# A change to a kernel

A Trainium2 kernel in raw Bass. Each change is traced through the code before it is run; then its result is given, and at the end why.

## The kernel

This version passes the check below. Parts that the changes do not touch are left out, as marked.

~~~python
from contextlib import ExitStack
import concourse.bass as bass
from concourse import mybir
from concourse.alu_op_type import AluOpType as ALU
P = 128
F32 = mybir.dt.float32
BF16 = mybir.dt.bfloat16
I32 = mybir.dt.int32
U32 = mybir.dt.uint32
ACT = mybir.ActivationFunctionType
AX_X = mybir.AxisListType.X
LN_EPS = 1e-5
def adaln_moe_kernel(nc, x, ids, w1, b1, w2, b2, gamma, beta, router_w,
                     expert_gate, expert_up, expert_down, shared_gate, shared_up, shared_down, out):
    B, S, H = x.shape
    L, _, A = w1.shape
    E, _, FF = expert_gate.shape
    K2 = FF // P
    T = B * S
    assert S == P and H == P and K2 == 2
    GROUPS = 2
    GB = B // GROUPS
# ... lines 23 to 29 stand in the diff
    slots_x = nc.dram_tensor("slots_x", (TILES * P, ROW), F32, kind="Internal").ap()
    slots_r = nc.dram_tensor("slots_r", (TILES * P, H), F32, kind="Internal").ap()
    out_rows = out.rearrange("b s h -> (b s) h")
    with ExitStack() as ctx:
        def sb(name, shape, dt=F32):
            return ctx.enter_context(nc.sbuf_tensor(name, shape, dt))
        def sem(name):
            return ctx.enter_context(nc.semaphore(name))
        bank = [ctx.enter_context(nc.psum_tensor(f"bank{i}", [P, 512], F32)) for i in range(8)]
        ident = sb("ident", [P, P])
# ... lines 40 to 49 stand in the diff
        x_tok = sb("x_tok", [P, B, H])
        ids_sb = sb("ids_sb", [L, B], I32)
        w1_all = sb("w1_all", [P, L, A])
        w2_all = sb("w2_all", [A + 1, L, H])
        b1_rows = sb("b1_rows", [L, A])
        gamma_rows = sb("gamma_rows", [L, H])
        beta_rows = sb("beta_rows", [L, H])
        rw_rows = sb("rw_rows", [E, H])
        gu_sh = sb("gu_sh", [P, 2, FF])
        down_sh = sb("down_sh", [P, K2, H])
        gu_ex = sb("gu_ex", [P, E, 2 * FF])
        down_ex = sb("down_ex", [P, E, K2, H])
        lang_hot = sb("lang_hot", [L, B])
        params = sb("params", [P, 3 * B + E])
        w1_sel = sb("w1_sel", [P, B, A])
        xT = sb("xT", [P, B, S])
        hT = sb("hT", [A + 1, B, S])
        stats = sb("stats", [P, B, 6])
        mv = sb("mv", [P, B, 2])
        std = sb("std", [P, B])
        eps = sb("eps", [P, 1])
        rstd = sb("rstd", [P, B])
        z = sb("z", [P, B, H])
        nT = sb("nT", [P, B, S])
        top = sb("top", [P, B])
        half_tanh = sb("half_tanh", [P, B])
        score = sb("score", [P, B])
        is_top = sb("is_top", [P, B, E])
        ranked = sb("ranked", [P, B, E])
# ... lines 79 to 85 stand in the diff
        slot_fix = sb("slot_fix", [P, B])
# ... lines 87 to 94 stand in the diff
        x_rows = sb("x_rows", [P, B, ROW])
        sg = sb("sg", [P, 2, 512])
        hs = sb("hs", [P, K2, T])
        r_rows = sb("r_rows", [P, B, H])
        slot_x = sb("slot_x", [P, TILES, ROW])
        slot_r = sb("slot_r", [P, TILES, H])
# ... lines 101 to 103 left out
        ehT = sb("ehT", [P, 2, K2, P])
        y = sb("y", [P, TILES, H])
        x_in = [sem(f"x_in{i}") for i in range(2)]
        ids_in, b1_in, w1_in, w2_in, par_in = sem("ids_in"), sem("b1_in"), sem("w1_in"), sem("w2_in"), sem("par_in")
        sh_in, gu_in, down_in = sem("sh_in"), sem("gu_in"), sem("down_in")
        pool_const, dve_const = sem("pool_const"), sem("dve_const")
        lang_hot_done, params_ps, params_done = sem("lang_hot_done"), sem("params_ps"), sem("params_done")
        w1_even, w1_odd, xT_ps, xT_done = sem("w1_even"), sem("w1_odd"), sem("xT_ps"), sem("xT_done")
        hT_ps, hT_even, hT_odd, v_ps = sem("hT_ps"), sem("hT_even"), sem("hT_odd"), sem("v_ps")
        stats_done, mv_done, std_done, rstd_done = sem("stats_done"), sem("mv_done"), sem("std_done"), sem("rstd_done")
# ... lines 114 to 120 stand in the diff
        fill_x, fill_r, x_out, r_out = sem("fill_x"), sem("fill_r"), sem("x_out"), sem("r_out")
        sg_ps, su_ps, sg_done, hs_done = sem("sg_ps"), sem("su_ps"), sem("sg_done"), sem("hs_done")
        sd_ps, r_done = sem("sd_ps"), sem("r_done")
        PIECES = [(E, E + 1), (E + 1, E + RARE), (0, 3), (3, E), (E + RARE, TILES)]
        slot_x_in = [sem(f"slot_x_in{i}") for i in range(len(PIECES))]
        slot_r_in = [sem(f"slot_r_in{i}") for i in range(len(PIECES))]
        class Run:
            def __init__(self, name, tiles, lag):
# ... lines 129 to 132 left out
                self.exT_ps, self.exT_done = sem(f"{name}_exT_ps"), sem(f"{name}_exT_done")
                self.gu_ps, self.eg_done, self.eh_done = sem(f"{name}_gu_ps"), sem(f"{name}_eg_done"), sem(f"{name}_eh_done")
                self.ehT_ps, self.ehT_done = sem(f"{name}_ehT_ps"), sem(f"{name}_ehT_done")
                self.y_ps, self.y_copied = sem(f"{name}_y_ps"), sem(f"{name}_y_copied")
                self.y_done, self.y_out = sem(f"{name}_y_done"), sem(f"{name}_y_out")
        rare = Run("rare", list(range(E + RARE, TILES)), lag=2)
# ... lines 139 to 149 stand in the diff
            return bk[0:A, at * S:(at + 1) * S]
        def load_numbers(engine, row, n, high):
            values = []
            for i in range(0, n, 4):
                regs = [engine.alloc_register(f"{row.name}_{k}") for k in range(i, min(i + 4, n))]
                engine.reg_load(regs, row[0:1, i:i + len(regs)])
                values += [engine.snap(r, min_val=0, max_val=high) for r in regs]
# ... lines 157 to 159 left out
        def _(sp):
            xr = x.rearrange("b s h -> s b h")
            sp.dma_start(x_tok[:, 0:GB, :], xr[:, 0:GB, :]).then_inc(x_in[0], 16)
            sp.dma_start(ids_sb[:], ids.rearrange("(a b) -> a b", a=1).to_broadcast([L, B])).then_inc(ids_in, 16)
            sp.dma_start(x_tok[:, GB:B, :], xr[:, GB:B, :]).then_inc(x_in[1], 16)
# ... lines 165 to 167 left out
            sp.dma_start(gamma_rows[:], gamma).then_inc(par_in, 16)
            sp.dma_start(beta_rows[:], beta).then_inc(par_in, 16)
            sp.dma_start(rw_rows[:], router_w).then_inc(par_in, 16)
            sp.dma_start(gu_sh[:, 0, :], shared_gate).then_inc(sh_in, 16)
            sp.dma_start(gu_sh[:, 1, :], shared_up).then_inc(sh_in, 16)
            sp.dma_start(down_sh[:], shared_down.rearrange("(k p) h -> p k h", p=P)).then_inc(sh_in, 16)
            sp.wait_ge(dve_const, 3)
            sp.dma_start(slots_x.rearrange("(j p) w -> p j w", p=P),
                         empty_row[:].unsqueeze(1).to_broadcast([P, TILES, ROW])).then_inc(fill_x, 16)
            sp.dma_start(slots_r.rearrange("(j p) h -> p j h", p=P),
                         empty_row[:, 0:H].unsqueeze(1).to_broadcast([P, TILES, H])).then_inc(fill_r, 16)
# ... lines 179 to 190 left out
        def _(pool):
            nc.gpsimd.memset(ident[:], 0.0).then_inc(pool_const, 1)
            pool.wait_ge(pool_const, 1)
            nc.gpsimd.affine_select(out=ident[:], in_=ident[:], compare_op=ALU.not_equal, fill=1.0, base=0,
                                    pattern=[[-1, P]], channel_multiplier=1).then_inc(pool_const, 1)
            nc.gpsimd.iota(lang_no[:], [[0, 1]], base=0, channel_multiplier=1,
                           allow_small_or_imprecise_dtypes=True).then_inc(pool_const, 1)
            pool.wait_ge(ids_in, 16)
            lang = load_numbers(nc.gpsimd, ids_sb, B, L - 1)
            pool.wait_ge(w1_in, 16)
# ... lines 201 to 225 stand in the diff
                    in_=x_rows[:, b, :], in_offset=None).then_inc(x_out, 16)
            pool.wait_ge(fill_r, 16)
            for b in range(B):
                pool.wait_ge(r_done, b + 1)
                nc.gpsimd.indirect_dma_start(
                    out=slots_r, out_offset=bass.IndirectOffsetOnAxis(ap=slot[:, b:b + 1], axis=0),
                    in_=r_rows[:, b, :], in_offset=None).then_inc(r_out, 16)
            def tiles_out(run):
                for i, tile in enumerate(run.tiles):
                    pool.wait_ge(slot_x_in[piece_of(tile)], 16)
                    pool.wait_ge(run.y_done, i + 1)
                    nc.gpsimd.indirect_dma_start(
                        out=out_rows,
                        out_offset=bass.IndirectOffsetOnAxis(ap=slot_x[:, tile, H:H + 1].bitcast(U32), axis=0),
# ... lines 240 to 248 left out
        def _(pe):
            def keep_warm(n, blocks=4):
                for _ in range(n):
                    nc.tensor.matmul(bank[7][:, 0:blocks * P], warm[:], warm[:].unsqueeze(1).to_broadcast([P, blocks, P]),
                                     start=True, stop=True)
            pe.wait_ge(warm_set, 1)
            keep_warm(8)
            pe.wait_ge(pool_const, 2)
            for g in range(GROUPS):
                pe.wait_ge(x_in[g], 16)
                for b in range(g * GB, (g + 1) * GB):
                    last = nc.tensor.transpose(bank[g][:, (b % GB) * S:(b % GB + 1) * S], x_tok[:, b, :], ident[:])
                last.then_inc(xT_ps, 1)
            lang = load_numbers(nc.tensor, ids_sb, B, L - 1)
            for g in range(GROUPS):
                pe.wait_ge(xT_done, g + 1)
                for b in [*range(g * GB, (g + 1) * GB, 2), *range(g * GB + 1, (g + 1) * GB, 2)]:
                    pe.wait_ge(w1_odd if b % 2 else w1_even, b // 2 + 1)
                    last = nc.tensor.matmul(h_place(b), w1_sel[:, b, :], xT[:, b, :], start=True, stop=True)
                    if b % GB >= GB - 2:
                        last.then_inc(hT_ps, 1)
                if g == 0:
                    pe.wait_ge(b1_in, 16)
                    pe.wait_ge(lang_hot_done, 1)
                    nc.tensor.matmul(bank[0][0:A, 2 * B:3 * B], b1_rows[:], lang_hot[:], start=True, stop=True
                                     ).then_inc(params_ps, 1)
            pe.wait_ge(w2_in, 32)
            pe.wait_ge(dve_const, 1)
            for g in range(GROUPS):
                for b in range(g * GB, (g + 1) * GB):
                    nc.tensor.matmul(bank[4 + g][:, (b % GB) * H:(b % GB + 1) * H], xT[:, b, :], ident[:],
                                     start=(b % GB == 0), stop=False, skip_group_check=True)
                for b in range(g * GB, (g + 1) * GB):
                    pe.wait_ge(hT_odd if b % 2 else hT_even, b // 2 + 1)
                    last = nc.tensor.matmul(bank[4 + g][:, (b % GB) * H:(b % GB + 1) * H], hT[:, b, :],
# ... lines 284 to 306 stand in the diff
                if i >= 2:
                    pe.wait_ge(hs_done, i - 1)
                nc.tensor.matmul(bank[SH_BANKS[k][u]][:, 0:(b - a) * S], gu_sh[:, u, k * P:(k + 1) * P],
# ... lines 310 to 367 stand in the diff
                    shared_up(K2 * (s + 1), 0)
                    shared_up(K2 * (s + 1), 1)
                shared_down(s)
                if s + 1 < len(SEGMENTS):
                    shared_up(K2 * (s + 1) + 1, 0)
                    shared_up(K2 * (s + 1) + 1, 1)
            def expert_tiles(run, expert):
                def turn_x(i):
# ... lines 376 to 378 left out
                    nc.tensor.transpose(bank[EX_X[i % 2]][:, 0:P], slot_x[:, run.tiles[i], 0:H], ident[:]
                                        ).then_inc(run.exT_ps, 1)
                def gate_up(i):
# ... lines 382 to 384 left out
                    if i < run.over:
                        last = nc.tensor.matmul(bank[EX_GU[i % 2]][:], exT[:, i % 2, :],
                                                gu_ex[:, bass.ds(expert[i], 1), :], start=True, stop=True)
                    else:
                        for k in range(2 * K2):
                            last = nc.tensor.matmul(bank[EX_GU[i % 2]][:, k * P:(k + 1) * P],
                                                    gu_ex[:, expert[i], k * P:(k + 1) * P], exT[:, i % 2, :],
                                                    start=True, stop=True)
                    last.then_inc(run.gu_ps, 1)
                def turn_h(i):
# ... lines 395 to 397 left out
                    for k in range(K2):
                        last = nc.tensor.transpose(bank[EX_H[i % 2]][:, k * P:(k + 1) * P],
                                                   eh[:, i % 3, k * P:(k + 1) * P], ident[:])
                    last.then_inc(run.ehT_ps, 1)
                def down(i):
# ... lines 403 to 408 left out
                    for k in range(K2):
                        hidden = ehT[:, i % 2, k, :] if i < run.over else eh[:, i % 3, k * P:(k + 1) * P]
                        last = nc.tensor.matmul(bank[EX_Y[i % 2]][:, 0:H], hidden,
                                                down_ex[:, bass.ds(expert[i], 1), k, :],
                                                start=(k == 0), stop=(k == K2 - 1))
                    last.then_inc(run.y_ps, 1)
                turn_x(0)
                for i in range(run.n + 2):
# ... lines 417 to 419 left out
                        down(i - 2)
                    if i < run.n:
                        gate_up(i)
                    if 0 <= i - 2 < run.over:
# ... lines 424 to 430 stand in the diff
            pe.wait_ge(down_in, 16)
            with nc.tensor.If(rare_in_use(nc.tensor)):
                expert_tiles(rare, expert[RARE:])
                pe.wait_ge(rare.y_copied, rare.n)
            keep_warm(8)
            expert_tiles(main, expert[:RARE] + list(range(E)))
        @block.scalar
        def _(act):
            act.dma_start(w1_all[:], w1.rearrange("l h a -> h l a")).then_inc(w1_in, 16)
            act.wait_ge(warm_set, 2)
            nc.scalar.activation(std[:, 0:1], eps[:], ACT.Sqrt)
            for g in range(GROUPS):
                act.wait_ge(xT_ps, g + 1)
                nc.scalar.activation(xT[:, g * GB:(g + 1) * GB, :], bank[g][:], ACT.Copy).then_inc(xT_done, 1)
            act.wait_ge(params_done, 1)
            for g in range(GROUPS):
                act.wait_ge(hT_ps, 2 * g + 1)
# ... lines 448 to 465 stand in the diff
                if i >= 2:
                    act.wait_ge(hs_done, i - 1)
# ... lines 468 to 481 stand in the diff
                    act.wait_ge(run.exT_ps, i + 1)
                    if i >= 2:
                        act.wait_ge(run.gu_ps, i - 1)
                    nc.scalar.activation(exT[:, i % 2, :], bank[EX_X[i % 2]][:, 0:P], ACT.Copy).then_inc(run.exT_done, 1)
                x_evacuate(0)
                for i in range(run.n):
# ... lines 488 to 492 left out
                    nc.scalar.activation(eg[:, i % 2, :], bank[EX_GU[i % 2]][:, 0:FF], ACT.Silu).then_inc(run.eg_done, 1)
# ... lines 494 to 498 left out
        def _(dve):
            nc.vector.memset(warm[:], 0.0).then_inc(warm_set, 1)
            nc.vector.memset(eps[:], LN_EPS).then_inc(warm_set, 1)
# ... lines 502 to 504 left out
            nc.vector.memset(empty_row[:, H:ROW].bitcast(I32), NO_TOKEN).then_inc(dve_const, 1)
            nc.vector.memset(ones[:], 1.0).then_inc(dve_const, 1)
            dve.wait_ge(ids_in, 16)
            dve.wait_ge(pool_const, 3)
            nc.vector.tensor_scalar(lang_hot[:], ids_sb[:], lang_no[0:L, :], None, ALU.is_equal).then_inc(lang_hot_done, 1)
# ... lines 510 to 513 left out
            dve.wait_ge(params_ps, 1)
            nc.vector.tensor_copy(params[0:A, 2 * B:3 * B], bank[0][0:A, 2 * B:3 * B]).then_inc(params_done, 1)
            dve.wait_ge(params_done, 1)
            for g in range(GROUPS):
                dve.wait_ge(hT_ps, 2 * g + 2)
                for b in range(g * GB + 1, (g + 1) * GB, 2):
                    nc.vector.tensor_scalar(hT[0:A, b, :], h_place(b), params[0:A, 2 * B + b:2 * B + b + 1], 0.0,
                                            ALU.add, ALU.max).then_inc(hT_odd, 1)
            def statistics(g):
                dve.wait_ge(v_ps, g + 1)
                for b in range(g * GB, (g + 1) * GB):
                    nc.vector.bn_stats(stats[:, b, :], bank[4 + g][:, (b % GB) * H:(b % GB + 1) * H]
                                       ).then_inc(stats_done, 1)
# ... lines 527 to 552 stand in the diff
                dve.wait_ge(su_ps, i + 1)
                nc.vector.tensor_tensor(hs[:, k, a * S:b * S], sg[:, i % 2, 0:(b - a) * S],
                                        bank[SH_BANKS[k][1]][:, 0:(b - a) * S], ALU.mult).then_inc(hs_done, 1)
# ... lines 556 to 609 stand in the diff
                residual(s)
            def expert_tiles(run):
                def gated(i):
                    dve.wait_ge(run.eg_done, i + 1)
                    if i >= 3:
                        dve.wait_ge(run.ehT_ps if i - 3 < run.over else run.y_ps, i - 2)
                    nc.vector.tensor_tensor(eh[:, i % 3, :], eg[:, i % 2, :], bank[EX_GU[i % 2]][:, FF:2 * FF],
                                            ALU.mult).then_inc(run.eh_done, 1)
                def y_copy(i):
                    dve.wait_ge(run.y_ps, i + 1)
                    nc.vector.tensor_copy(y[:, run.tiles[i], :], bank[EX_Y[i % 2]][:, 0:H]).then_inc(run.y_copied, 1)
                def add_r(i):
# ... lines 622 to 624 left out
                    nc.vector.tensor_tensor(y[:, tile, :], y[:, tile, :], slot_r[:, tile, :], ALU.add
# ... lines 626 to 664 left out
~~~

## The check

Each version is built for the chip and then run in the instruction-level simulator with its race detector on. The run must end, and the outputs must be finite and agree with the reference within bounds. A version can fail by a data race, a semaphore race, a deadlock, NaN or inf, wrong values, a read of memory that it has not written, or a refusal by the build. The simulator fills memory that was never written with NaN and refuses most reads of bytes that still belong to an earlier tile. The race detector takes semaphore waits and drains, with what follows from them, as order. Queue order serves between TensorE's matmuls and transposes, except in the row-tile case below; on another engine it does not order a compute instruction's write after an earlier compute instruction's read, whatever the distance. It also counts as data races, when nothing orders them, two engines on one PSUM bank and 32-partition quadrant, reads included; two matmuls from different row tiles of one tiling mode into one bank and quadrant; and two Pool instructions in which different Q7 cores both read or both write the same 16 partitions, the cores being counted from each operand's start partition. A wait on an engine's compute instruction covers its earlier compute instructions. Most reads of SBUF or PSUM bytes last written under another tensor's name are refused, padding included.

## Change 1, to the kernel above

~~~diff
--- before.py
+++ after.py
@@ -23,7 +23,10 @@
     OVER = (T - P) // P
     TILES = E + OVER
     RARE = 4
-    COUNT = 2 * E
+    FIRST, KEPT, USED = 0, E, 2 * E
+    AGAIN = 2 * E + 1
+    ALL = AGAIN + E
+    COUNT = ALL + 1
     ROW = H + 1
     SEGMENTS = [(0, 4), (4, B)]
     NO_TOKEN = 4 * T
@@ -40,10 +43,12 @@
         tri = sb("tri", [P, P], BF16)
         ones = sb("ones", [P, P], BF16)
         rev = sb("rev", [P, E])
-        before = sb("before", [E, E + 1], BF16)
-        behind = sb("behind", [1, E + 1], BF16)
+        from_first = sb("from_first", [E, ALL], BF16)
+        from_all = sb("from_all", [E, E + 1], BF16)
+        behind = sb("behind", [1, E], BF16)
         thresholds = sb("thresholds", [E, OVER])
         bounds = sb("bounds", [1, OVER, E - 1])
+        steps = sb("steps", [1, OVER])
         warm = sb("warm", [P, P], BF16)
         lang_no = sb("lang_no", [P, 1])
         empty_row = sb("empty_row", [P, ROW])
@@ -79,7 +84,7 @@
         first = sb("first", [P, B])
         hot = sb("hot", [P, B, E], BF16)
         over_k = sb("over_k", [E, OVER])
-        over_n = sb("over_n", [E, 1], BF16)
+        over_n = sb("over_n", [E, GROUPS], BF16)
         base = sb("base", [P, B])
         place_hot = sb("place_hot", [P, B, E])
         place = sb("place", [P, B])
@@ -87,8 +92,17 @@
         shift_hot = sb("shift_hot", [P, B, E])
         shift = sb("shift", [P, B])
         shifted = sb("shifted", [P, B])
+        table = sb("table", [P, AGAIN])
+        pair_hot = sb("pair_hot", [P, GB, 2, E])
+        pair = sb("pair", [P, GB, 2])
+        beyond = sb("beyond", [P, GB])
+        slot_near = sb("slot_near", [P, GB])
         slot = sb("slot", [P, B], U32)
-        past = sb("past", [1, OVER, E - 1])
+        starts = sb("starts", [1, E])
+        starts_kept = sb("starts_kept", [1, E])
+        past = sb("past", [1, OVER, 2, E - 1])
+        past_sum = sb("past_sum", [1, OVER])
+        own = sb("own", [1, OVER])
         over_ex_f = sb("over_ex_f", [1, OVER])
         over_size = sb("over_size", [1, 1], I32)
         over_ex = sb("over_ex", [1, OVER], I32)
@@ -114,7 +128,8 @@
         z_done, zT_ps = sem("z_done"), sem("zT_ps")
         nT_act, nT_dve = sem("nT_act"), sem("nT_dve")
         logits_ps, top_done, tanh_done, score_done = sem("logits_ps"), sem("top_done"), sem("tanh_done"), sem("score_done")
-        route, hot_done, pos_ps, pos_read = sem("route"), sem("hot_done"), sem("pos_ps"), sem("pos_read")
+        route = [sem(f"route{g}") for g in range(GROUPS)]
+        hot_done, pos_ps, pos_read, table_done = sem("hot_done"), sem("pos_ps"), sem("pos_read"), sem("table_done")
         count_ps, over_n_done, shift_ps, warm_set = sem("count_ps"), sem("over_n_done"), sem("shift_ps"), sem("warm_set")
         slot_done, over_ex_done = sem("slot_done"), sem("over_ex_done")
         n_ps, scaled = sem("n_ps"), sem("scaled")
@@ -139,11 +154,12 @@
         main = Run("main", list(range(E, E + RARE)) + list(range(E)), lag=4)
         def rare_in_use(engine):
             engine.wait_ge(over_ex_done, 2)
-            return engine.value_load(over_size[0:1, 0:1], min_val=-P, max_val=P * (OVER - 1)) > P * (RARE - 1)
+            return engine.value_load(over_size[0:1, 0:1], min_val=0, max_val=P * OVER) > P * RARE
         def piece_of(j):
             return next(i for i, (a, b) in enumerate(PIECES) if a <= j < b)
         EX_X, EX_GU, EX_H, EX_Y = (2, 5), (0, 1), (4, 7), (3, 6)
-        SH_BANKS = [(4, 7), (0, 1)]
+        NUM = (2, 5)
+        SH_BANKS = [(0, 7), (1, 2)]
         def h_place(b):
             bk = bank[(2, 3, 6, 7)[2 * (b // GB) + b % 2]]
             at = (b % GB) // 2
@@ -201,25 +217,42 @@
             for b in range(0, B, 2):
                 nc.gpsimd.tensor_copy(w1_sel[:, b:b + 1, :], w1_all[:, bass.ds(lang[b], 1), :]).then_inc(w1_even, 1)
             nc.gpsimd.memset(tri[:], 1.0).then_inc(pool_const, 1)
-            nc.gpsimd.memset(before[:], float(P)).then_inc(pool_const, 1)
-            pool.wait_ge(pool_const, 5)
+            nc.gpsimd.memset(from_first[:, FIRST:E], float(P)).then_inc(pool_const, 1)
+            nc.gpsimd.memset(from_first[:, KEPT:KEPT + E], 0.0).then_inc(pool_const, 1)
+            nc.gpsimd.memset(from_first[:, USED:USED + 1], float(P)).then_inc(pool_const, 1)
+            nc.gpsimd.memset(from_first[:, AGAIN:ALL], -float(P)).then_inc(pool_const, 1)
+            nc.gpsimd.memset(from_all[:], float(P)).then_inc(pool_const, 1)
+            pool.wait_ge(pool_const, 9)
             nc.gpsimd.affine_select(out=tri[:], in_=tri[:], compare_op=ALU.is_gt, fill=0.0, base=0,
                                     pattern=[[1, P]], channel_multiplier=-1).then_inc(pool_const, 1)
-            nc.gpsimd.affine_select(out=before[:], in_=before[:], compare_op=ALU.is_gt, fill=0.0, base=0,
+            nc.gpsimd.affine_select(out=from_first[:, FIRST:E], in_=from_first[:, FIRST:E], compare_op=ALU.is_gt,
+                                    fill=0.0, base=0, pattern=[[1, E]], channel_multiplier=-1).then_inc(pool_const, 1)
+            nc.gpsimd.affine_select(out=from_first[:, KEPT:KEPT + E], in_=from_first[:, KEPT:KEPT + E],
+                                    compare_op=ALU.not_equal, fill=float(P), base=0, pattern=[[1, E]],
+                                    channel_multiplier=-1).then_inc(pool_const, 1)
+            nc.gpsimd.affine_select(out=from_first[:, AGAIN:ALL], in_=from_first[:, AGAIN:ALL], compare_op=ALU.is_gt,
+                                    fill=float(P), base=0, pattern=[[1, E]], channel_multiplier=-1).then_inc(pool_const, 1)
+            pool.wait_ge(pool_const, 13)
+            nc.gpsimd.affine_select(out=from_first[:, AGAIN:ALL], in_=from_first[:, AGAIN:ALL],
+                                    compare_op=ALU.not_equal, fill=0.0, base=0, pattern=[[1, E]],
+                                    channel_multiplier=-1).then_inc(pool_const, 1)
+            nc.gpsimd.affine_select(out=from_all[:], in_=from_all[:], compare_op=ALU.is_gt, fill=0.0, base=0,
                                     pattern=[[1, E + 1]], channel_multiplier=-1).then_inc(pool_const, 1)
             nc.gpsimd.iota(rev[:], [[-1, E]], base=E, channel_multiplier=0,
                            allow_small_or_imprecise_dtypes=True).then_inc(pool_const, 1)
-            nc.gpsimd.iota(behind[:], [[-P, E + 1]], base=P * (E - 1), channel_multiplier=0,
+            nc.gpsimd.iota(behind[:], [[-P, E]], base=P * (E - 1), channel_multiplier=0,
                            allow_small_or_imprecise_dtypes=True).then_inc(pool_const, 1)
             nc.gpsimd.iota(thresholds[:], [[P, OVER]], base=P, channel_multiplier=0,
                            allow_small_or_imprecise_dtypes=True).then_inc(pool_const, 1)
             nc.gpsimd.iota(bounds[:], [[P, OVER], [-P, E - 1]], base=P * (E - 2), channel_multiplier=0,
                            allow_small_or_imprecise_dtypes=True).then_inc(pool_const, 1)
+            nc.gpsimd.iota(steps[:], [[P, OVER]], base=0, channel_multiplier=0,
+                           allow_small_or_imprecise_dtypes=True).then_inc(pool_const, 1)
             nc.gpsimd.iota(x_rows[:, :, H].bitcast(I32), [[P, B]], base=0, channel_multiplier=1).then_inc(pool_const, 1)
-            pool.wait_ge(pool_const, 12)
+            pool.wait_ge(pool_const, 21)
             pool.wait_ge(fill_x, 16)
-            pool.wait_ge(slot_done, 1)
             for b in range(B):
+                pool.wait_ge(slot_done, b // GB + 1)
                 pool.wait_ge(scaled, b + 1)
                 nc.gpsimd.indirect_dma_start(
                     out=slots_x, out_offset=bass.IndirectOffsetOnAxis(ap=slot[:, b:b + 1], axis=0),
@@ -284,23 +317,25 @@
                                             w2_all[:, bass.ds(lang[b], 1), :], start=False, stop=(b % GB == GB - 1),
                                             skip_group_check=True)
                 last.then_inc(v_ps, 1)
-            pe.wait_ge(par_in, 48)
+                if g == 0:
+                    pe.wait_ge(par_in, 48)
+                    pe.wait_ge(xT_done, 2)
+                    nc.tensor.matmul(bank[1][:, 0:B], gamma_rows[:], lang_hot[:], start=True, stop=True)
+                    nc.tensor.matmul(bank[1][:, B:2 * B], beta_rows[:], lang_hot[:], start=True, stop=True)
+                    nc.tensor.transpose(bank[1][:, 3 * B:3 * B + E], rw_rows[:], ident[0:E, 0:E]).then_inc(params_ps, 1)
+            keep_warm(1)
             pe.wait_ge(params_done, 1)
-            nc.tensor.matmul(bank[1][:, 0:B], gamma_rows[:], lang_hot[:], start=True, stop=True)
-            nc.tensor.matmul(bank[1][:, B:2 * B], beta_rows[:], lang_hot[:], start=True, stop=True)
-            nc.tensor.transpose(bank[1][:, 3 * B:3 * B + E], rw_rows[:], ident[0:E, 0:E]).then_inc(params_ps, 1)
-            keep_warm(8)
             def turn_z(b, at):
                 pe.wait_ge(z_done, b + 1)
                 return nc.tensor.transpose(at, z[:, b, :], ident[:])
-            def router(g):
-                for b in range(g * GB, (g + 1) * GB):
+            def router(first, end):
+                for b in range(first, end):
                     if b in (4, 5):
                         pe.wait_ge(nT_dve, b - 3)
                     else:
                         pe.wait_ge(nT_act, b + 1 if b < 4 else b - 1)
-                    last = nc.tensor.matmul(bank[2][:, b * E:(b + 1) * E], nT[:, b, :], params[:, 3 * B:3 * B + E],
-                                            start=True, stop=True)
+                    last = nc.tensor.matmul(bank[NUM[b // GB]][:, (b % GB) * E:(b % GB + 1) * E], nT[:, b, :],
+                                            params[:, 3 * B:3 * B + E], start=True, stop=True)
                 return last
             def shared_up(i, u):
                 (a, b), k = SEGMENTS[i // K2], i % K2
@@ -310,58 +345,70 @@
                                  nT[:, a:b, :], start=True, stop=True).then_inc(su_ps if u else sg_ps, 1)
             def shared_down(s):
                 pe.wait_ge(hs_done, K2 * (s + 1))
-                pe.wait_ge(scaled, GB)
-                pe.wait_ge(pos_read, 1)
+                pe.wait_ge(scaled, B)
                 for b in range(*SEGMENTS[s]):
                     if b >= 2:
                         pe.wait_ge(r_done, b - 1)
                     for k in range(K2):
-                        last = nc.tensor.matmul(bank[(3, 2)[b % 2]][:, 0:H], hs[:, k, b * S:(b + 1) * S],
+                        last = nc.tensor.matmul(bank[(3, 6)[b % 2]][:, 0:H], hs[:, k, b * S:(b + 1) * S],
                                                 down_sh[:, k, :], start=(k == 0), stop=(k == K2 - 1))
                     last.then_inc(sd_ps, 1)
+            def turn_n(g):
+                for b in range(g * GB, (g + 1) * GB):
+                    last = nc.tensor.transpose(bank[3 + 3 * g][:, (b % GB) * H:(b % GB + 1) * H], nT[:, b, :], ident[:])
+                last.then_inc(n_ps, 1)
+            def count(g):
+                pe.wait_ge(hot_done, g + 1)
+                for b in range(g * GB, (g + 1) * GB):
+                    last = nc.tensor.matmul(bank[4][0:E, COUNT:COUNT + 1], hot[:, b, :], ones[:, 0:1],
+                                            start=False, stop=False, skip_group_check=True)
+                last.then_inc(count_ps, 1)
+            def places(g):
+                at = bank[NUM[g]]
+                nc.tensor.matmul(at[:, 0:GB * E], tri[:], hot[:, g * GB:(g + 1) * GB, :], start=True, stop=False,
+                                 skip_group_check=True)
+                for b in range((g + 1) * GB - 1):
+                    after = max(b + 1, g * GB) - g * GB
+                    last = nc.tensor.matmul(at[:, after * E:GB * E], ones[:],
+                                            hot[:, b:b + 1, :].to_broadcast([P, GB - after, E]),
+                                            start=False, stop=(b == (g + 1) * GB - 2), skip_group_check=True)
+                last.then_inc(pos_ps, 1)
             for b in range(GB):
                 keep_warm(1, 2)
                 last = turn_z(b, bank[0][:, b * S:(b + 1) * S])
             last.then_inc(zT_ps, 1)
+            keep_warm(3)
+            router(0, GB).then_inc(logits_ps, 1)
+            turn_n(0)
             pe.wait_ge(params_done, 2)
             for b in (4, 5):
-                keep_warm(1, 2)
                 last = turn_z(b, bank[1][:, (b - 4) * S:(b - 3) * S])
             last.then_inc(zT_ps, 1)
+            pe.wait_ge(sh_in, 48)
+            shared_up(0, 0)
             for b in (6, 7):
-                keep_warm(1, 2)
                 last = turn_z(b, bank[6][:, (b - 6) * S:(b - 5) * S])
             last.then_inc(zT_ps, 1)
-            keep_warm(1)
-            router(0)
-            keep_warm(1)
-            router(1).then_inc(logits_ps, 1)
-            def turn_n(g):
-                for b in range(g * GB, (g + 1) * GB):
-                    last = nc.tensor.transpose(bank[3 + 3 * g][:, (b % GB) * H:(b % GB + 1) * H], nT[:, b, :], ident[:])
-                last.then_inc(n_ps, 1)
-            turn_n(0)
-            pe.wait_ge(sh_in, 48)
-            shared_up(0, 0)
-            pe.wait_ge(pool_const, 12)
+            pe.wait_ge(pool_const, 21)
             pe.wait_ge(dve_const, 4)
-            pe.wait_ge(hot_done, 1)
-            for b in range(B):
-                last = nc.tensor.matmul(bank[5][0:E, COUNT:COUNT + 1], hot[:, b, :], ones[:, 0:1], start=(b == 0), stop=(b == B - 1))
-            last.then_inc(count_ps, 1)
-            nc.tensor.matmul(bank[2][:, 0:B * E], tri[:], hot[:], start=True, stop=False, skip_group_check=True)
-            for b in range(B - 1):
-                last = nc.tensor.matmul(bank[2][:, (b + 1) * E:B * E], ones[:],
-                                        hot[:, b:b + 1, :].to_broadcast([P, B - 1 - b, E]),
-                                        start=False, stop=(b == B - 2), skip_group_check=True)
-            last.then_inc(pos_ps, 1)
+            nc.tensor.matmul(bank[4][:, FIRST:FIRST + E], ones[0:1, :], behind[:], start=True, stop=False,
+                             skip_group_check=True)
+            count(0)
+            places(0)
+            router(4, 6)
+            pe.wait_ge(over_n_done, 1)
+            nc.tensor.matmul(bank[4][:, 0:ALL], over_n[:, 0:1].to_broadcast([E, P]), from_first[:], start=False, stop=False,
+                             skip_group_check=True).then_inc(shift_ps, 1)
+            router(6, B).then_inc(logits_ps, 1)
+            shared_up(0, 1)
             turn_n(1)
-            pe.wait_ge(over_n_done, 1)
-            nc.tensor.matmul(bank[5][:, 0:E + 1], ones[0:1, :], behind[:], start=True, stop=False)
-            nc.tensor.matmul(bank[5][:, 0:E + 1], over_n[:].to_broadcast([E, P]), before[:],
-                             start=False, stop=True).then_inc(shift_ps, 1)
-            shared_up(0, 1)
+            pe.wait_ge(table_done, 1)
+            count(1)
+            places(1)
             shared_up(1, 0)
+            pe.wait_ge(over_n_done, 2)
+            nc.tensor.matmul(bank[4][:, AGAIN:ALL + 1], over_n[:, 1:2].to_broadcast([E, P]), from_all[:], start=False,
+                             stop=True, skip_group_check=True).then_inc(shift_ps, 1)
             shared_up(1, 1)
             for s in range(len(SEGMENTS)):
                 if s + 1 < len(SEGMENTS):
@@ -424,7 +471,7 @@
                         down(i - 2)
                     if 1 <= i <= run.over:
                         turn_h(i - 1)
-            pe.wait_ge(over_ex_done, 1)
+            pe.wait_ge(over_ex_done, 2)
             expert = load_numbers(nc.tensor, over_ex, OVER, E - 1)
             pe.wait_ge(r_done, B)
             pe.wait_ge(gu_in, 32)
@@ -448,18 +495,19 @@
                 for b in range(g * GB, (g + 1) * GB, 2):
                     nc.scalar.activation(hT[0:A, b, :], h_place(b), ACT.Relu,
                                          bias=params[0:A, 2 * B + b:2 * B + b + 1]).then_inc(hT_even, 1)
-            for g in range(GROUPS):
+            def deviation(g):
                 act.wait_ge(mv_done, (g + 1) * GB)
                 nc.scalar.activation(std[:, g * GB:(g + 1) * GB], mv[:, g * GB:(g + 1) * GB, 1], ACT.Sqrt, bias=eps[:]
                                      ).then_inc(std_done, 1)
-            act.wait_ge(std_done, GROUPS)
-            nc.scalar.activation(half_tanh[:, 0:1], eps[:], ACT.Silu)
-            act.wait_ge(params_done, 2)
-            for b in (0, 1, 2, 3, 6, 7):
+            def affine(b):
                 act.wait_ge(zT_ps, 1 if b < GB else 3)
                 at = bank[0][:, b * S:(b + 1) * S] if b < GB else bank[6][:, (b - 6) * S:(b - 5) * S]
                 nc.scalar.activation(nT[:, b, :], at, ACT.Identity,
                                      scale=params[:, b:b + 1], bias=params[:, B + b:B + b + 1]).then_inc(nT_act, 1)
+            def half_tanhs(g):
+                act.wait_ge(top_done, g + 1)
+                nc.scalar.activation(half_tanh[:, g * GB:(g + 1) * GB], top[:, g * GB:(g + 1) * GB], ACT.Tanh, scale=0.5
+                                     ).then_inc(tanh_done, 1)
             def gate_silu(i):
                 n = (SEGMENTS[i // K2][1] - SEGMENTS[i // K2][0]) * S
                 act.wait_ge(sg_ps, i + 1)
@@ -468,14 +516,26 @@
                 nc.scalar.activation(sg[:, i % 2, 0:n], bank[SH_BANKS[i % K2][0]][:, 0:n], ACT.Silu).then_inc(sg_done, 1)
             def scale_rows(b):
                 act.wait_ge(n_ps, b // GB + 1)
+                act.wait_ge(score_done, b // GB + 1)
                 nc.scalar.activation(x_rows[:, b, 0:H], bank[3 + 3 * (b // GB)][:, (b % GB) * H:(b % GB + 1) * H],
                                      ACT.Copy, scale=score[:, b:b + 1]).then_inc(scaled, 1)
-            act.wait_ge(top_done, 1)
-            nc.scalar.activation(half_tanh[:], top[:], ACT.Tanh, scale=0.5).then_inc(tanh_done, 1)
-            act.wait_ge(score_done, 1)
-            for b in range(B):
+            deviation(0)
+            act.wait_ge(params_done, 2)
+            for b in range(GB):
+                affine(b)
+            deviation(1)
+            act.wait_ge(std_done, GROUPS)
+            nc.scalar.activation(half_tanh[:, B - 1:B], eps[:], ACT.Silu)
+            half_tanhs(0)
+            for b in (6, 7):
+                affine(b)
+            for b in range(GB):
                 scale_rows(b)
-            for i in range(K2 * len(SEGMENTS)):
+            gate_silu(0)
+            half_tanhs(1)
+            for b in range(GB, B):
+                scale_rows(b)
+            for i in range(1, K2 * len(SEGMENTS)):
                 gate_silu(i)
             def expert_tiles(run):
                 def x_evacuate(i):
@@ -527,26 +587,27 @@
                 for b in range(g * GB, (g + 1) * GB):
                     dve.wait_ge(stats_done, b + 1)
                     nc.vector.bn_aggr(mv[:, b, :], stats[:, b, :]).then_inc(mv_done, 1)
-            def normalize(g):
+            def deviation(g):
                 dve.wait_ge(std_done, g + 1)
                 nc.vector.reciprocal(rstd[:, g * GB:(g + 1) * GB], std[:, g * GB:(g + 1) * GB]).then_inc(rstd_done, 1)
-                dve.wait_ge(rstd_done, g + 1)
-                for b in range(g * GB, (g + 1) * GB):
-                    nc.vector.tensor_scalar(z[:, b, :], bank[4 + g][:, (b % GB) * H:(b % GB + 1) * H],
-                                            mv[:, b, 0:1], rstd[:, b:b + 1], ALU.subtract, ALU.mult).then_inc(z_done, 1)
+            def normalize(b):
+                dve.wait_ge(rstd_done, b // GB + 1)
+                nc.vector.tensor_scalar(z[:, b, :], bank[4 + b // GB][:, (b % GB) * H:(b % GB + 1) * H],
+                                        mv[:, b, 0:1], rstd[:, b:b + 1], ALU.subtract, ALU.mult).then_inc(z_done, 1)
+            def affine(b):
+                dve.wait_ge(zT_ps, 2)
+                nc.vector.tensor_scalar(nT[:, b, :], bank[1][:, (b - 4) * S:(b - 3) * S],
+                                        params[:, b:b + 1], params[:, B + b:B + b + 1], ALU.mult, ALU.add
+                                        ).then_inc(nT_dve, 1)
             statistics(0)
-            statistics(1)
-            normalize(0)
             dve.wait_ge(params_ps, 2)
             nc.vector.tensor_copy(params[:, 0:2 * B], bank[1][:, 0:2 * B])
             nc.vector.tensor_copy(params[:, 3 * B:3 * B + E], bank[1][:, 3 * B:3 * B + E]).then_inc(params_done, 1)
-            normalize(1)
-            dve.wait_ge(params_done, 2)
-            dve.wait_ge(zT_ps, 2)
-            for b in (4, 5):
-                nc.vector.tensor_scalar(nT[:, b, :], bank[1][:, (b - 4) * S:(b - 3) * S],
-                                        params[:, b:b + 1], params[:, B + b:B + b + 1], ALU.mult, ALU.add
-                                        ).then_inc(nT_dve, 1)
+            deviation(0)
+            for b in range(GB):
+                normalize(b)
+            statistics(1)
+            deviation(1)
             def shared_hidden(i):
                 (a, b), k = SEGMENTS[i // K2], i % K2
                 dve.wait_ge(sg_done, i + 1)
@@ -556,54 +617,140 @@
             def residual(s):
                 for b in range(*SEGMENTS[s]):
                     dve.wait_ge(sd_ps, b + 1)
-                    nc.vector.tensor_tensor(r_rows[:, b, :], bank[(3, 2)[b % 2]][:, 0:H], x_tok[:, b, :], ALU.add
+                    nc.vector.tensor_tensor(r_rows[:, b, :], bank[(3, 6)[b % 2]][:, 0:H], x_tok[:, b, :], ALU.add
                                             ).then_inc(r_done, 1)
-            dve.wait_ge(logits_ps, 1)
-            dve.wait_ge(pool_const, 12)
-            logits = bank[2][:, 0:B * E].rearrange("p (b e) -> p b e", b=B)
-            nc.vector.tensor_reduce(top[:], logits, AX_X, ALU.max).then_inc(top_done, 1)
-            dve.wait_ge(top_done, 1)
-            nc.vector.tensor_tensor(is_top[:], logits, top[:].unsqueeze(2).to_broadcast([P, B, E]),
-                                    ALU.is_equal).then_inc(route, 1)
-            dve.wait_ge(route, 1)
-            nc.vector.tensor_tensor(ranked[:], is_top[:], rev[:].unsqueeze(1).to_broadcast([P, B, E]),
-                                    ALU.mult).then_inc(route, 1)
-            dve.wait_ge(tanh_done, 1)
-            nc.vector.tensor_scalar(score[:], half_tanh[:], 0.5, 0.5, ALU.mult, ALU.add).then_inc(score_done, 1)
-            dve.wait_ge(route, 2)
-            nc.vector.tensor_reduce(first[:], ranked[:], AX_X, ALU.max).then_inc(route, 1)
-            dve.wait_ge(route, 3)
-            nc.vector.tensor_tensor(hot[:], ranked[:], first[:].unsqueeze(2).to_broadcast([P, B, E]),
-                                    ALU.is_equal).then_inc(hot_done, 1)
-            nc.vector.tensor_scalar(base[:], first[:], -float(P), float(P * E), ALU.mult, ALU.add).then_inc(route, 1)
-            dve.wait_ge(count_ps, 1)
-            nc.vector.tensor_scalar(over_k[:], thresholds[:], bank[5][0:E, COUNT:COUNT + 1], None, ALU.is_lt, ALU.add,
-                                    accum_out=over_n[:]).then_inc(over_n_done, 1)
-            dve.wait_ge(pos_ps, 1)
-            dve.wait_ge(hot_done, 1)
-            before_me = bank[2][:, 0:B * E].rearrange("p (b e) -> p b e", b=B)
-            nc.vector.tensor_tensor(place_hot[:], before_me, hot[:], ALU.mult).then_inc(pos_read, 1)
-            dve.wait_ge(pos_read, 1)
-            nc.vector.tensor_reduce(place[:], place_hot[:], AX_X, ALU.add).then_inc(route, 1)
-            dve.wait_ge(route, 5)
-            nc.vector.tensor_tensor(slot_fix[:], place[:], base[:], ALU.add).then_inc(route, 1)
-            dve.wait_ge(shift_ps, 1)
-            nc.vector.tensor_tensor(shift_hot[:], hot[:], bank[5][:, 0:E].unsqueeze(1).to_broadcast([P, B, E]),
-                                    ALU.mult).then_inc(route, 1)
-            dve.wait_ge(route, 7)
-            nc.vector.tensor_reduce(shift[:], shift_hot[:], AX_X, ALU.add).then_inc(route, 1)
-            dve.wait_ge(route, 8)
-            nc.vector.scalar_tensor_tensor(out=shifted[:], in0=place[:], scalar=float(P), in1=shift[:],
-                                           op0=ALU.is_ge, op1=ALU.mult).then_inc(route, 1)
-            dve.wait_ge(route, 9)
-            nc.vector.tensor_tensor(slot[:], slot_fix[:], shifted[:], ALU.add).then_inc(slot_done, 1)
-            nc.vector.tensor_tensor(past[:], bank[5][0:1, 1:E].unsqueeze(1).to_broadcast([1, OVER, E - 1]), bounds[:],
-                                    ALU.is_le).then_inc(route, 1)
-            dve.wait_ge(route, 10)
-            nc.vector.tensor_reduce(over_ex_f[:], past[:], AX_X, ALU.add).then_inc(route, 1)
-            dve.wait_ge(route, 11)
+            def of(g, t):
+                return t[:, g * GB:(g + 1) * GB]
+            def numbers(g):
+                return bank[NUM[g]][:, 0:GB * E].rearrange("p (b e) -> p b e", b=GB)
+            def find_top(g):
+                dve.wait_ge(logits_ps, g + 1)
+                nc.vector.tensor_reduce(of(g, top), numbers(g), AX_X, ALU.max).then_inc(top_done, 1)
+            def find_is_top(g):
+                dve.wait_ge(top_done, g + 1)
+                nc.vector.tensor_tensor(of(g, is_top), numbers(g), of(g, top).unsqueeze(2).to_broadcast([P, GB, E]),
+                                        ALU.is_equal).then_inc(route[g], 1)
+            def find_ranked(g):
+                dve.wait_ge(route[g], 1)
+                nc.vector.tensor_tensor(of(g, ranked), of(g, is_top), rev[:].unsqueeze(1).to_broadcast([P, GB, E]),
+                                        ALU.mult).then_inc(route[g], 1)
+            def find_first(g):
+                dve.wait_ge(route[g], 2)
+                nc.vector.tensor_reduce(of(g, first), of(g, ranked), AX_X, ALU.max).then_inc(route[g], 1)
+            def find_hot(g):
+                dve.wait_ge(route[g], 3)
+                nc.vector.tensor_tensor(of(g, hot), of(g, ranked), of(g, first).unsqueeze(2).to_broadcast([P, GB, E]),
+                                        ALU.is_equal).then_inc(hot_done, 1)
+            def find_base(g):
+                nc.vector.tensor_scalar(of(g, base), of(g, first), -float(P), float(P * E), ALU.mult, ALU.add
+                                        ).then_inc(route[g], 1)
+            def find_score(g):
+                dve.wait_ge(tanh_done, g + 1)
+                nc.vector.tensor_scalar(of(g, score), of(g, half_tanh), 0.5, 0.5, ALU.mult, ALU.add
+                                        ).then_inc(score_done, 1)
+            def find_over_n(g):
+                dve.wait_ge(count_ps, g + 1)
+                if g:
+                    dve.wait_ge(over_n_done, g)
+                nc.vector.tensor_scalar(over_k[:], thresholds[:], bank[4][0:E, COUNT:COUNT + 1], None, ALU.is_lt,
+                                        ALU.add, accum_out=over_n[:, g:g + 1]).then_inc(over_n_done, 1)
+            def find_place_hot(g):
+                dve.wait_ge(pos_ps, g + 1)
+                dve.wait_ge(hot_done, g + 1)
+                nc.vector.tensor_tensor(of(g, place_hot), numbers(g), of(g, hot), ALU.mult).then_inc(pos_read, 1)
+            def find_place(g):
+                dve.wait_ge(pos_read, g + 1)
+                nc.vector.tensor_reduce(of(g, place), of(g, place_hot), AX_X, ALU.add).then_inc(route[g], 1)
+            def find_slot_fix(g):
+                dve.wait_ge(route[g], 5)
+                nc.vector.tensor_tensor(of(g, slot_fix), of(g, place), of(g, base), ALU.add).then_inc(route[g], 1)
+            def find_shift_hot(g):
+                dve.wait_ge(shift_ps, g + 1)
+                at = AGAIN if g else FIRST
+                nc.vector.tensor_tensor(of(g, shift_hot), of(g, hot),
+                                        bank[4][:, at:at + E].unsqueeze(1).to_broadcast([P, GB, E]),
+                                        ALU.mult).then_inc(route[g], 1)
+            def find_shift(g, step):
+                dve.wait_ge(route[g], step)
+                nc.vector.tensor_reduce(of(g, shift), of(g, shift_hot), AX_X, ALU.add).then_inc(route[g], 1)
+            def find_shifted(g, step, what):
+                dve.wait_ge(route[g], step)
+                nc.vector.scalar_tensor_tensor(out=of(g, shifted), in0=what, scalar=float(P), in1=of(g, shift),
+                                               op0=ALU.is_ge, op1=ALU.mult).then_inc(route[g], 1)
+            def find_slot(g, step, near):
+                dve.wait_ge(route[g], step)
+                nc.vector.tensor_tensor(of(g, slot), near, of(g, shifted), ALU.add).then_inc(slot_done, 1)
+            dve.wait_ge(pool_const, 21)
+            normalize(4)
+            normalize(5)
+            find_top(0)
+            normalize(6)
+            find_is_top(0)
+            normalize(7)
+            find_ranked(0)
+            find_first(0)
+            affine(4)
+            find_hot(0)
+            find_score(0)
+            find_base(0)
+            affine(5)
+            find_over_n(0)
+            find_place_hot(0)
+            find_place(0)
+            find_slot_fix(0)
+            find_shift_hot(0)
+            nc.vector.tensor_copy(table[:], bank[4][:, 0:AGAIN]).then_inc(table_done, 1)
+            find_shift(0, 7)
+            find_shifted(0, 8, of(0, place))
+            find_top(1)
+            find_slot(0, 9, of(0, slot_fix))
+            find_is_top(1)
+            find_ranked(1)
+            find_first(1)
+            find_hot(1)
+            find_base(1)
+            dve.wait_ge(hot_done, 2)
+            dve.wait_ge(table_done, 1)
+            nc.vector.tensor_tensor(pair_hot[:], of(1, hot).unsqueeze(2).to_broadcast([P, GB, 2, E]),
+                                    table[:, FIRST:2 * E].rearrange("p (k e) -> p k e", k=2).unsqueeze(1)
+                                    .to_broadcast([P, GB, 2, E]), ALU.mult).then_inc(route[1], 1)
+            find_over_n(1)
+            find_place_hot(1)
+            dve.wait_ge(route[1], 5)
+            nc.vector.tensor_reduce(pair[:], pair_hot[:], AX_X, ALU.add).then_inc(route[1], 1)
+            dve.wait_ge(pos_read, 2)
+            nc.vector.tensor_reduce(of(1, place), of(1, place_hot), AX_X, ALU.add).then_inc(route[1], 1)
+            find_score(1)
+            dve.wait_ge(route[1], 7)
+            nc.vector.tensor_tensor(of(1, slot_fix), of(1, place), of(1, base), ALU.add).then_inc(route[1], 1)
+            nc.vector.scalar_tensor_tensor(out=of(1, shifted), in0=of(1, place), scalar=float(P), in1=pair[:, :, 0],
+                                           op0=ALU.is_ge, op1=ALU.mult).then_inc(route[1], 1)
+            find_shift_hot(1)
+            nc.vector.tensor_tensor(beyond[:], of(1, place), pair[:, :, 1], ALU.subtract).then_inc(route[1], 1)
+            dve.wait_ge(route[1], 9)
+            nc.vector.tensor_tensor(slot_near[:], of(1, slot_fix), of(1, shifted), ALU.add).then_inc(route[1], 1)
+            find_shift(1, 10)
+            find_shifted(1, 13, beyond[:])
+            find_slot(1, 14, slot_near[:])
+            nc.vector.tensor_tensor(starts_kept[:], table[0:1, FIRST:E], table[0:1, KEPT:KEPT + E], ALU.add
+                                    ).then_inc(route[1], 1)
+            nc.vector.tensor_tensor(past[:, :, 0, :], table[0:1, 1:E].unsqueeze(1).to_broadcast([1, OVER, E - 1]),
+                                    bounds[:], ALU.is_le).then_inc(route[1], 1)
+            nc.vector.tensor_scalar(own[:], steps[:], table[0:1, USED:USED + 1], float(E - 1), ALU.is_ge, ALU.mult
+                                    ).then_inc(route[1], 1)
+            dve.wait_ge(route[1], 17)
+            nc.vector.tensor_tensor(starts[:], starts_kept[:], bank[4][0:1, AGAIN:ALL], ALU.add).then_inc(route[1], 1)
+            dve.wait_ge(route[1], 18)
+            nc.vector.tensor_tensor(past[:, :, 1, :], starts[:, 1:E].unsqueeze(1).to_broadcast([1, OVER, E - 1]),
+                                    bounds[:], ALU.is_le).then_inc(route[1], 1)
+            dve.wait_ge(route[1], 19)
+            nc.vector.tensor_reduce(past_sum[:], past[:].rearrange("p j k e -> p j (k e)"), AX_X, ALU.add
+                                    ).then_inc(route[1], 1)
+            dve.wait_ge(route[1], 20)
+            nc.vector.tensor_tensor(over_ex_f[:], past_sum[:], own[:], ALU.subtract).then_inc(route[1], 1)
+            nc.vector.tensor_copy(over_size[:], bank[4][0:1, ALL:ALL + 1]).then_inc(over_ex_done, 1)
+            dve.wait_ge(route[1], 21)
             nc.vector.tensor_copy(over_ex[:], over_ex_f[:]).then_inc(over_ex_done, 1)
-            nc.vector.tensor_copy(over_size[:], bank[5][0:1, E:E + 1]).then_inc(over_ex_done, 1)
             for s in range(len(SEGMENTS)):
                 for k in range(K2):
                     shared_hidden(s * K2 + k)
~~~

### Trace

1. Hunks in the diff's order.
 - Constants: FIRST=0, KEPT=E, USED=2E, AGAIN=2E+1, ALL=3E+1, COUNT=3E+2.
 - Buffers: `from_first`, `from_all`, `steps`, `table`, `pair_hot`, `pair`, `beyond`, `slot_near`, `starts`, `past` and others; `over_n` gains two columns.
 - Semaphores: `route` becomes two, and `table_done` is new.
 - `rare_in_use` takes a new limit; NUM=(2,5); SH_BANKS=[(0,7),(1,2)].
 - Pool: constants to `pool_const` 21, and `slot_done` waited per group.
 - PE: gamma/beta matmuls move to g==0; router, count and places go per group; number sums go to bank 4; `shared_down` goes to banks 3 and 6.
 - ACT: reordered by group. DVE: routing split in two, with a table for group 1.

2. Pool count. Three increments precede. `tri` gives 4, four `from_first` memsets give 8, `from_all` gives 9, and the wait is 9. Four affine_selects give 13, and the wait is 13 before AGAIN is rewritten. Then come AGAIN 14, from_all 15, rev 16, behind 17, thresholds 18, bounds 19, steps 20, x_rows 21. All waiters use 21. All operands start at partition 0, so each core keeps its own partitions.

3. Params on bank 1. Does the earlier matmul overwrite x transposes that ACT is still reading? `pe.wait_ge(xT_done, 2)` stands before it, and h uses banks 2, 3, 6, 7. DVE copies after `params_ps` 2; PE waits `params_done` 2 before `turn_z(4)` writes bank 1. The DVE's own `params_done` 2 wait is gone, but `affine` waits `zT_ps` 2, which PE raises after its own wait on `params_done` 2. Ordered.

4. Bank 4. It held v of group 0, read by `normalize(0..3)`; PE has waited z_done 8. The `behind` matmul has start=True: per the Trainium skill's PSUM page this clears the written bits of the whole bank over the quadrants written, here all four. Columns 0..E-1 are then set.
 - `count(0)` writes column 3E+2: first trip overwrites, trips 2 to 4 add.
 - The `from_first` matmul over 0:3E+1 adds on 0..E-1 and overwrites the rest.
 - `count(1)` adds.
 - `from_all` over 2E+1..3E+1 adds on E columns and overwrites column ALL, whose bit is clear.
 Each sum is as intended.

5. Do DVE reads of bank 4 meet PE writes? `find_over_n(0)` finishes before `over_n_done` 1, which gates the shift matmul. `find_shift_hot(0)` and the `table` copy finish before `table_done`, which gates `count(1)`. `find_over_n(1)` gates the last matmul through `over_n_done` 2. Later reads (`starts`, `over_size`) precede `over_ex_done` 2, which PE now awaits before expert work on banks 4 and 7. No overlap.

6. Bank 2. Logits 0 are read by `find_top(0)` and `find_is_top(0)`; `count(0)` waits hot_done 1 before `places(0)`. `find_place_hot(0)` reads it; the next writer is `shared_up(1, 1)`, after `over_n_done` 2. The removed `pos_read` wait is thereby covered. Bank 5: `router(4, 6)` comes after z_done 8, so all normalize reads ended; `places(1)` comes after hot_done 2.

7. Other banks. Bank 0: `shared_up(0, 0)` follows nT_act 4. Bank 7: h reads were awaited through hT_odd, and keep_warm is PE's own. Bank 1: `shared_up(1, 0)` follows nT_dve 2. Bank 6: `turn_n(1)` follows nT_act 6. Banks 3 and 6 in `shared_down` follow `scaled` 8; a reused bank waits r_done b-1. Second segment: i=2 waits hs_done 1, i=3 waits hs_done 2.

8. Deadlock. PE: z 0..3, router 0..3, z 4,5, z 6,7, hot 0. DVE: normalize 4,5, top 0 (needs logits 1, already possible), normalize 6, is_top, normalize 7, then hot. ACT: affine 0..3, deviation(1), tanh 0 (top_done 1), affine 6,7. `find_score(0)` needs tanh 1 only. `find_shift_hot(0)` needs router 4,5 from affine 4,5, already issued. `find_top(1)` needs logits 2 from nT_act 6. `find_score(1)` needs tanh 2, behind scale_rows 0..3 and `gate_silu(0)`, whose inputs are early. `find_shift_hot(1)` needs PE's last matmul, fed by `over_n_done` 2. No cycle.

9. route[0]: is_top 1, ranked 2, first 3, base 4, place 5, slot_fix 6, shift_hot 7, shift 8, shifted 9; waits 5, 7, 8, 9 match. route[1]: base 4, pair_hot 5, pair 6, place 7, slot_fix 8, shifted 9, shift_hot 10, beyond 11, slot_near 12, shift 13, shifted 14, starts_kept 15, past 16, own 17, starts 18, past 19, sum 20, over_ex_f 21. Is `shifted` rewritten while `slot_near` reads it? The second write waits 13, past 12, so the read has ended. `over_k` reuse waits `over_n_done`. `find_base` reads `first` after the wait on 3.

10. Arithmetic. With n0, n1 the overflow tiles after each group, S0 and N1 their prefix sums and U the total of n0, slot tile k>=1 of group 0 is E+S0+k-1, which FIRST gives. For k>n0 in group 1 the target is E+U+N1-S0+k-1-n0. The difference is U-n0-2*S0+N1 = (sum above e) - S0 + N1, exactly AGAIN, with diagonal 0. `beyond` >= P means place >= P*(1+n0): correct. `places(1)`: b=0..3 add to columns from 0, b=4,5,6 from E, 2E, 3E; stop at b=6. Correct.

11. Tile experts. starts = FIRST+KEPT+AGAIN gives U-S0+N1 plus the `behind` term, compared with the same `bounds`. For tile j<U the second half counts 0; for j>=U the first half gives E-1, removed by `own`. Range stays 0..E-1. `over_size` is P*total against P*RARE, with maximum 7P: the same test as before, without the -P.

12. Legality. `pair_hot` has three free dimensions, and the skill's DVE scalar-operands page gives tensor_tensor three 3-D patterns; partitions are counted separately. No instruction takes two PSUM tensors. `table` is fully written over 128 partitions before use, from columns 0..2E, all set by the shift matmul. Added bytes per partition are small.

13. Pool scatter. b<4 waits slot_done 1, later b slot_done 2; DVE writes other columns of `slot` meanwhile. The r scatters follow slot_done 2. ACT's dummy Silu on column B-1 precedes `half_tanhs(1)` through nT_act, logits and top_done.

14. Weighing: no fault was found. The riskiest access is bank 4, shared by counts, shifts and reads; `table_done` before `count(1)` and `over_n_done` before each sum close it. The remaining doubt is the four-dimensional `pair_hot` operand and the lines left out. The forecast is a pass.

Verdict before the run: it passes the check (chance of passing: 86 in 100).

### Result

The version passed the check.

## Why change 1 passed

A near version failed with a data race:

~~~text
RaceCondition: Single-core race (core 0)
WRITE(slots_x) without proper synchronization with prior op WRITE(slots_x) that updates x_out to 32, but this WRITE only waited on x_out >= 0. Both are SDMA packets (numbered per (queue, engine) ring, over the whole run, in the order their producers registered them): prior is packet #1 on SWDGE queue 0 (qPoolDynamic) engine 13; current is packet #2 on SWDGE queue 0 (qPoolDynamic) engine 10: different SDMA engines of one queue, and nothing but a waited semaphore orders packets across engines. Remedy: wait the earlier DMA's semaphore before issuing the later one, or keep every packet of one dest [cut]
[cut]
~~~

From that version to this one:

~~~diff
--- before.py
+++ after.py
@@ -362,5 +362,5 @@
                 for b in range(g * GB, (g + 1) * GB):
                     last = nc.tensor.matmul(bank[4][0:E, COUNT:COUNT + 1], hot[:, b, :], ones[:, 0:1],
-                                            start=(b == 0), stop=False, skip_group_check=True)
+                                            start=False, stop=False, skip_group_check=True)
                 last.then_inc(count_ps, 1)
             def places(g):
@@ -392,10 +392,10 @@
             pe.wait_ge(pool_const, 21)
             pe.wait_ge(dve_const, 4)
+            nc.tensor.matmul(bank[4][:, FIRST:FIRST + E], ones[0:1, :], behind[:], start=True, stop=False,
+                             skip_group_check=True)
             count(0)
             places(0)
             router(4, 6)
             pe.wait_ge(over_n_done, 1)
-            nc.tensor.matmul(bank[4][:, FIRST:FIRST + E], ones[0:1, :], behind[:], start=False, stop=False,
-                             skip_group_check=True)
             nc.tensor.matmul(bank[4][:, 0:ALL], over_n[:, 0:1].to_broadcast([E, P]), from_first[:], start=False, stop=False,
                              skip_group_check=True).then_inc(shift_ps, 1)
~~~

The place that could most easily break is the written bits of bank 4. The v group of `bank[4 + g]` for g=0 writes 4 x 128 = 512 columns on 128 partitions, so every bit is set. The `behind` matmul must overwrite, on every partition, because DVE uses `bank[4][:, at:at + E]` for each token.

The new first matmul, `ones[0:1, :], behind[:], start=True`, writes 128 partitions and clears all four quadrants; `count` then runs with `start=False` on clear bits. The PSUM skill page gives the rule: a start clears the bank only on the quadrants that its output touches.

In the near version the only start was `start=(b == 0)` in `count`, whose output is `bank[4][0:E, ...]`. E is not printed, but `gu_ex` and `down_ex` take 3 KiB per expert and partition, so within the roughly 208 KiB usable it is at most 69, and at least partitions 96 to 127 kept their bits. There `behind` and `from_first` were added to old v values. `slot` went wrong, and two scatters into `slots_x` most likely named the same rows: the message's unordered WRITE against WRITE. The message shows the collision, not the bad slots.

On a chip. No chip run of this version is shown, and a pass in the simulator leaves that open.

The trace in hindsight. The forecast was right. Step 4 decided it: it took the `behind` matmul's start as clearing "here all four" quadrants, then followed each column as overwrite or add. Step 14 named bank 4 as the riskiest place but credited `table_done` and `over_n_done`; those order the reads, while the near version fell on the written bits that step 4 had closed. No step that the forecast rests on is false; only step 1's wording that `over_n` gains two columns is off, since it goes from one column to two. Recounted: `pool_const` reaches 21, `route[1]` reaches 21, COUNT is 3E+2, and AGAIN plus `from_all` gives the sum above e, minus S0, plus N1. The result settles the doubt over the `pair_hot` operand in the build and simulator. The left-out lines were not relied on.

To carry over. When several matmul groups are moved into one PSUM bank, check that the first one with start=True writes every 32-partition quadrant the later start=False matmuls use; a start on a narrow output leaves old bits set elsewhere, and the fault may surface far off, as colliding scatter rows.
